# A change to a kernel

A Trainium2 kernel in raw Bass. Each change is traced through the code before it is run; then its result is given, and at the end why.

## The inputs

From the reference program:

~~~python
kernel_name = 'mk_cond_seq_d1_seqx_r4_3995c1'
~~~

The reference program's inputs, by name, type and shape:

~~~text
x: float32 [8, 512, 256]
cond_2048: float32 [8, 512]
mask_BxS_ff1: float32 [8, 512]
L0_cond_norm_w: float32 [256]
L0_cond_norm_b: float32 [256]
L0_cond_q_w: float32 [256, 256]
L0_cond_q_b: float32 [256]
L0_cond_k_w: float32 [256, 256]
L0_cond_k_b: float32 [256]
L0_cond_v_w: float32 [256, 256]
L0_cond_v_b: float32 [256]
L0_cond_emb_w: float32 [512, 512]
L0_cond_emb_b: float32 [512]
L0_cond_sb_norm_w: float32 [256]
L0_cond_sb_norm_b: float32 [256]
L0_cond_out_w: float32 [256, 256]
L0_cond_out_b: float32 [256]
~~~

## The kernel

This version passes the check below. Parts that the changes do not touch are left out, as marked.

~~~python
from contextlib import ExitStack
import concourse.bass as bass
from concourse import mybir
F32 = mybir.dt.float32
BF16 = mybir.dt.bfloat16
ALU = mybir.AluOpType
ACT = mybir.ActivationFunctionType
AXIS_X = mybir.AxisListType.X
P = 128
B, T, D = 8, 512, 256
HEADS = 16
HD = D // HEADS
TE = 512
EPS = 1e-5
MASKED = 1000000.0
CH = T // P
KD = D // P
KE = TE // P
GH = 4
NG = HEADS // GH
GC = GH * HD
STEPS = NG * CH
UNITS = STEPS * GH
MAX_LEAD = 6
PAIRS = GH // 2
P_SLOTS = 4
ST_BANKS = 2
# ... lines 28 to 30 left out
ROWS_PROD = 3 * HD
# ... lines 32 to 34 left out
VW = 32
# ... lines 36 to 42 left out
A, Z, AZ = (0,), (1,), (0, 1)
JOBS = {
    0: ("proj", 3, 0, Z), 1: ("outp", 1, -2, A), 2: ("outp", 1, -2, Z),
    3: ("proj", 0, 1, A), 4: ("proj", 0, 1, Z), 5: ("vproj", 0, 1, A), 6: ("vproj", 0, 1, Z),
    7: ("proj", 1, 1, A), 8: ("proj", 1, 1, Z), 9: ("vproj", 1, 1, A), 10: ("vproj", 1, 1, Z),
    11: ("proj", 2, 1, A), 12: ("proj", 2, 1, Z), 13: ("outp", 0, -1, A), 14: ("outp", 0, -1, Z),
    15: ("proj", 3, 1, A),
}
FIRST_JOBS = {1: ("xturn", 0, 1, AZ), 2: ("xturn", 1, 1, AZ), 3: ("proj", 0, 1, AZ), 5: ("vproj", 0, 1, AZ),
              6: ("proj", 1, 1, AZ), 7: ("vproj", 1, 1, AZ), 8: ("proj", 2, 1, AZ), 15: ("proj", 3, 1, A)}
SIDE = {0: ("xturn", 0, 1), 1: ("yturn", 3, -1), 2: ("xturn", 1, 1), 5: ("yturn", 0, 0), 7: ("hturn", 0, -1),
        9: ("yturn", 1, 0), 10: ("hturn", 1, -1), 13: ("yturn", 2, 0)}
LAST_JOBS = {0: ("proj", 3, 0, Z), 1: ("outp", 1, -2, A), 2: ("outp", 1, -2, Z)}
LAST_SIDE = {1: ("yturn", 3, -1), 5: ("yturn", 0, 0), 6: ("hturn", 0, -1), 7: ("hturn", 1, -1),
             9: ("yturn", 1, 0), 13: ("yturn", 2, 0)}
# ... lines 58 to 64 left out
LATE = {(2, 1): ("proj", 3, 0), (6, 1): ("proj", 0, 1), (11, 1): ("hturn", 0, -1), (10, 1): ("proj", 1, 1),
        (12, 0): ("hturn", 1, -1), (14, 1): ("proj", 2, 1)}
LATE_FIRST = {(11, 0): ("proj", 1, 1), (14, 1): ("proj", 2, 1)}
X_STAT = {(11, 0): (0,), (11, 2): (1,), (12, 2): (2,), (13, 1): (3,), (15, 0): (4,)}
Y_STAT = {(2, 2): (0,), (3, 0): (1,), (3, 2): (2,), (4, 0): (3, 4)}
X_STAT_FIRST = 5
TURN_STEP = 8
EMBEDDING = {(0, 13): 0, (0, 14): 1, (1, 1): 2, (1, 2): 3}
EMBEDDING_LOADS = (0, 1, 2, 3, 5, 6, 7, 9, 10)
WARM_FIRST = {2: 5, 8: 4}
# ... lines 75 to 81 stand in the diff
    kind, i, db = table[step][0:3]
    return (kind, i, b + db) + table[step][3:]
def of_loop(b, first, middle, last):
    return first if isinstance(b, int) and b == -1 else last if isinstance(b, int) and b == B - 1 else middle
def wide(b, t):
    return isinstance(b, int) and b == B - 1 and t >= WIDE_STEP
def short(b, t):
    return isinstance(b, int) and b == B - 1 and t >= SHORT_STEP
def job_at(b, step):
    if step < 0:
        b, step = b - 1, step + STEPS
    return work_at(of_loop(b, FIRST_JOBS, JOBS, LAST_JOBS), b, step)
def side_at(b, step):
    if step < 0:
        b, step = b - 1, step + STEPS
    return work_at(of_loop(b, {}, SIDE, LAST_SIDE), b, step)
# ... lines 98 to 104 left out
def exists(batch):
    return not isinstance(batch, int) or 0 <= batch < B
def job_exists(kind, b, db):
    if isinstance(b, int) and b == B and kind in ("hturn", "outp"):
        return False
    return exists(b + db)
def wait(engine, semaphore, count):
    if not isinstance(count, int) or count > 0:
        engine.wait_ge(semaphore, count)
def wait_apart(engine, met, semaphore, count):
    if not isinstance(count, int):
        engine.wait_ge(met, 1)
    wait(engine, semaphore, count)
def attention_layer(nc, x, cond, mask, norm_w, norm_b, q_w, q_b, k_w, k_b, v_w, v_b,
                    emb_w, emb_b, sb_w, sb_b, out_w, out_b, out):
    with ExitStack() as ctx:
# ... lines 121 to 124 left out
        def sem(name):
            return ctx.enter_context(nc.semaphore(name))
        w_qk = sb("w_qk", [P, KD, NG, 2 * GC])
        w_v = sb("w_v", [P, KD, D])
        w_o = sb("w_o", [P, KD, D])
        w_e = sb("w_e", [P, KE, 2 * D])
# ... lines 131 to 136 left out
        vb_row = sb("vb_row", [P, D])
        ob_row = sb("ob_row", [P, D])
        ident = sb("ident", [P, P])
        exponent = sb("exponent", [P, CH])
# ... lines 141 to 156 left out
        x_in = sb("x_in", [P, CH, D])
        spacer = sb("spacer", [P, 1])
# ... lines 159 to 163 left out
        x_norm = sb("x_norm", [P, CH, D])
# ... lines 165 to 168 left out
        q_rows = sb("q_rows", [P, NG, GH, T], BF16)
        k_rows = sb("k_rows", [P, NG, GH, T], BF16)
        negmax = sb("negmax", [P, 2, GH * CH])
        max_parts = sb("max_parts", [GH * CH, 2, 2, P], BF16)
        v_plain = sb("v_plain", [P, CH, D])
        v_biased = sb("v_biased", [P, CH, GC])
        v_rows = sb("v_rows", [P, CH, HEADS, VW])
        probs = sb("probs", [P, P_SLOTS, GH, T])
        y_t = sb("y_t", [P, T])
        y_recip = sb("y_recip", [P, CH, GH])
        y = sb("y", [P, CH, D])
        y_stats = sb("y_stats", [P, CH, 6])
        y_mv = sb("y_mv", [P, CH, 2])
        y_last_stats = sb("y_last_stats", [P, CH, 2, 6])
        y_negmean = sb("y_negmean", [P, CH])
        y_vareps = sb("y_vareps", [P, CH])
        y_rstd = sb("y_rstd", [P, CH])
        y_norm = sb("y_norm", [P, CH, D])
        h_tanh = sb("h_tanh", [P, KD, T])
        h_lin = sb("h_lin", [P, KD, T])
        h_t = sb("h_t", [P, KD, T])
        last_warm = sb("last_warm", [P, 1])
        x_res = sb("x_res", [P, CH, D])
        out_sb = sb("out_sb", [P, CH, D])
        st_ps = [psum(f"st_ps{i}", [P, T]) for i in range(ST_BANKS)]
        mx_ps = [psum(f"mx_ps{i}", [P, 2, T]) for i in range(PAIRS)]
        pv_ps = psum("pv_ps", [P, T])
        job_ps = psum("job_ps", [P, T])
        qk_dram = nc.dram_tensor("qk_dram", (NG, COPIES, HD, 2 * GH, T), BF16, kind="Internal").ap()
# ... lines 198 to 218 left out
        mask_col_ready = sem("mask_col_ready")
        silu_ready = sem("silu_ready")
        cond_turned = sem("cond_turned")
        cond_ready = sem("cond_ready")
        emb_ready = sem("emb_ready")
        emb_loaded = sem("emb_loaded")
        maskp_ready = sem("maskp_ready")
        setup_chain = sem("setup_chain")
        pool_chain = sem("pool_chain")
# ... lines 228 to 233 stand in the diff
        last_out = sem("last_out")
        max_ready = sem("max_ready")
        st_ready = sem("st_ready")
        pv_done = sem("pv_done")
        turned = {k: sem(f"{k}_done") for k in ("proj", "yturn", "cturn", "xturn", "hturn", "outp", "vproj")}
        max_done = sem("max_done")
        exp_done = sem("exp_done")
        full_ready = sem("full_ready")
        part0_ready = sem("part0_ready")
# ... lines 243 to 251 left out
        recip_ready = sem("recip_ready")
        y_ready = sem("y_ready")
        x_bn = sem("x_bn")
        y_bn = sem("y_bn")
# ... lines 256 to 258 left out
        y_stat_ready = sem("y_stat_ready")
        y_rstd_ready = sem("y_rstd_ready")
# ... lines 261 to 266 left out
        h_ready = sem("h_ready")
# ... lines 268 to 273 left out
        def emptied(kind, i, batch):
            if kind == "proj":
                return full_ready, NG * batch + i + 1
            if kind == "yturn":
                return y_ready, NG * batch + i + 1
            of = {"xturn": xt_ready, "vproj": v_plain_ready, "hturn": h_lin_ready, "outp": out_ready}[kind]
            return of, 2 * batch + i + 1
        first_ps = {("xturn", 0): job_ps[:, :], ("xturn", 1): mx_ps[0][:, 0, :], ("proj", 0): mx_ps[0][:, 1, :],
                    ("vproj", 0): mx_ps[1][:, 0, :], ("proj", 1): mx_ps[1][:, 1, :], ("vproj", 1): job_ps[:, :],
                    ("proj", 2): st_ps[0][:, :], ("proj", 3): job_ps[:, :]}
        def job_bank(kind, i, b):
            return first_ps[kind, i] if isinstance(b, int) and b == -1 else job_ps[:, :]
        def side_bank(b, t):
            return job_ps[:, :] if short(b, t) else mx_ps[0][:, 0, :]
        def bank_freed(t, b):
            if isinstance(b, int) and b == -1:
# ... lines 290 to 292 left out
            for back in range(t - 1, t - STEPS, -1):
                if isinstance(b, int) and b == 0 and back < 0:
# ... lines 295 to 306 left out
        last_ps = [[mx_ps[i][:, k, :] for k in range(KD)] for i in range(2)]
        last_out_ps = [st_ps[0], pv_ps, job_ps, st_ps[1]]
        late_out_ps = [job_ps, st_ps[1]]
        wide_ps = [st_ps[0][:, :], st_ps[1][:, :], mx_ps[1][:, 0, :], mx_ps[1][:, 1, :]]
        def st_bank(b, t, h):
            return wide_ps[h] if wide(b, t) else st_ps[h % ST_BANKS][:, :]
        def in_prologue(batch, i):
            return isinstance(batch, int) and batch == 0 and i < NG - 1
        def last_body(b):
            return isinstance(b, int) and b == B
        def copies(i, side, own, rest):
            heads = slice(side * GH + PAIRS * own, side * GH + PAIRS * (own + 1))
            of = qk_dram[i, rest:rest + PARTS, :, heads, :].rearrange("s l h t -> l s (h t)")
            return of if side == 0 else of[:, ::-1]
        def fill_rows(engine, i, half, own):
            at = HALF * half + PARTS
            heads = slice(PAIRS * own, PAIRS * (own + 1))
            filled = own_filled[i] if half == own else rest_filled[i]
            for side, rows in enumerate((q_rows, k_rows)):
                engine.dma_start(rows[at:at + ROWS_PROD, i, heads, :].rearrange("p h t -> p (h t)"),
                                 copies(i, side, own, half != own)).then_inc(filled, 16)
        def fill_halves(engine, i, halves, n):
            engine.wait_ge(copies_saved, 16 * PARTS * (n + 1))
            for half in halves:
                fill_rows(engine, i, half, half)
            engine.wait_ge(rest_saved, 16 * (n + 1))
            for half in halves:
                fill_rows(engine, i, half, 1 - half)
        def max_row(g, part):
            return q_rows[ROW_MAX + part:ROW_MAX + part + 1, g, :, :].rearrange("p h (c t) -> p (h c) t", t=P)
        block = ctx.enter_context(nc.Block())
        @block.tensor
        def _(pe):
            def keep_warm(ps, count):
                for _ in range(count):
                    pe.matmul(ps[:, :], warm_in[:, 0:P], warm_in[:, :], start=True, stop=True)
            pe.wait_ge(warm_ready, 1)
            keep_warm(pv_ps, 8)
            pe.wait_ge(consts_ready, 1)
            pe.wait_ge(mask_loaded, 16)
            for c in range(CH):
                mm = pe.transpose(st_ps[0][:, c * B:(c + 1) * B], mask_in[:, c * P:(c + 1) * P], ident[0:B, 0:B])
            mm.then_inc(mask_turned, 1)
            keep_warm(pv_ps, WARM_MASK)
            def turn_cond():
                pe.wait_ge(silu_ready, 1)
                for k in range(KE):
                    mm = pe.transpose(st_ps[1][:, k * B:(k + 1) * B], cond_silu[:, k * P:(k + 1) * P], ident[0:B, 0:B])
                mm.then_inc(cond_turned, 1)
            def embedding(m):
# ... lines 357 to 362 left out
                for k in range(KE):
                    mm = pe.matmul(job_ps[:, m * B:(m + 1) * B], w_e[:, k, m * P:(m + 1) * P], cond_t[:, k, :],
                                   start=(k == 0), stop=(k == KE - 1))
                mm.then_inc(emb_ready, 1)
            def max_quad(b, t):
                ahead = t + MAX_LEAD
                mb, step = (b, ahead) if ahead < STEPS else (b + 1, ahead - STEPS)
# ... lines 370 to 374 left out
                first = isinstance(mb, int) and mb == 0
                for j in range(PAIRS):
                    if first and step == 0:
# ... lines 378 to 383 left out
                    wait(pe, max_done, PAIRS * (STEPS * mb + step - 1) + j + 1)
                    if j == 0 and side_at(b, t - 1) and not short(b, t - 1):
                        wait(pe, *emptied(*side_at(b, t - 1)))
# ... lines 387 to 389 left out
                    for half in range(2):
                        base, h = HALF * half, PAIRS * half + j
                        pe.matmul(mx_ps[j][:, half, :], q_rows[base:base + ROWS_MX, g, h, c * P:(c + 1) * P],
                                  k_rows[base:base + ROWS_MX, g, h, :], start=True, stop=True,
                                  tile_position=(base, 0)).then_inc(max_ready, 1)
                    if first:
                        keep_warm(pv_ps, WARM_MAX.get((step, j), 0))
            def max_turn(b, t):
# ... lines 398 to 400 left out
                pe.wait_ge(max_done, PAIRS * CH * (NG * d + i + 1))
                pe.transpose(mx_ps[1][0:GH * CH, 0, 0:P], negmax[:, i % 2, :], ident[:, :]).then_inc(turned["cturn"], 1)
            def st_unit(b, t, h):
# ... lines 404 to 406 left out
                if c == 0 and h == 0:
                    pe.wait_ge(rest_filled[g], REST_DMAS * 16 * (b + 1))
                    pe.wait_ge(max_filled[g], 2 * 16 * (b + 1))
                    if isinstance(b, int) and b == 0 and g == 0:
                        pe.wait_ge(cond_ready, 1)
                        pe.wait_ge(part0_ready, NG - 1)
                u = GH * t + h
                if wide(b, t) and t > WIDE_STEP:
                    pe.wait_ge(exp_done, UNITS * b + u - GH + 1)
                elif wide(b, t) and h >= ST_BANKS:
                    pe.wait_ge(max_done, PAIRS * STEPS * B)
# ... lines 418 to 422 left out
            def pv_step(b, t):
                b, t = (b, t - 1) if t else (b - 1, STEPS - 1)
                if not exists(b):
                    return
                g, c = t // CH, t % CH
                if c == 0:
                    pe.wait_ge(v_ready, NG * b + g + 1)
                    wait(pe, yt_ready, NG * b + g)
                pe.wait_ge(exp_done, UNITS * b + GH * (t + 1))
                for h in range(GH):
# ... lines 433 to 451 stand in the diff
                        for c in range(2):
                            mm = pe.transpose(last_ps[half][k][:, c * P:(c + 1) * P],
                                              y_norm[:, 2 * half + c, k * P:(k + 1) * P], ident[:, :])
                        mm.then_inc(last_turned, 1)
                for half in range(2):
                    if half == 1:
                        pe.wait_ge(out_ready, 2 * (B - 1))
                    for k in range(KD):
                        pe.wait_ge(last_h, KD * half + k + 1)
                        for c in range(2):
                            tok = (2 * half + c) * P
                            mm = pe.matmul(last_out_ps[2 * half + c][:, 0:D], h_t[:, k, tok:tok + P], w_o[:, k, :],
                                           start=(k == 0), stop=(k == KD - 1))
                            if k == KD - 1:
                                mm.then_inc(last_chunk, 1)
            def turn_x(ps, i, d):
                pe.wait_ge(x_norm_ready, CH * (d + 1))
                for c in range(CH):
                    mm = pe.transpose(ps[:, c * P:(c + 1) * P], x_norm[:, c, i * P:(i + 1) * P], ident[:, :])
                return mm
            def job(t, b):
                if not job_at(b, t):
                    return
                kind, i, d, halves = job_at(b, t)
# ... lines 476 to 478 left out
                if isinstance(b, int) and (b, t - 1) in EMBEDDING:
                    pe.wait_ge(setup_chain, 6 + EMBEDDING[b, t - 1] + 1)
                if kind == "proj":
                    if isinstance(d, int) and d == 0 and i == 0:
                        pe.wait_ge(qk_loaded, QK_DMAS * 16)
                    pe.wait_ge(xt_ready, KD * (d + 1))
                    for k in halves:
                        mm = pe.matmul(ps, w_qk[:, k, i, :], x_norm_t[:, k, :], start=(k == 0), stop=(k == KD - 1))
                elif kind == "vproj":
                    if isinstance(d, int) and d == 0:
                        pe.wait_ge(v_loaded, V_DMAS * 16)
                    pe.wait_ge(xt_ready, KD * (d + 1))
                    for c in halves:
                        tok = (2 * i + c) * P
                        for k in range(KD):
                            mm = pe.matmul(ps[:, c * D:(c + 1) * D], x_norm_t[:, k, tok:tok + P], w_v[:, k, :],
                                           start=(k == 0), stop=(k == KD - 1))
                elif kind == "xturn":
                    turn_x(ps, i, d).then_inc(turned["xturn"], 1)
                    return
                else:
                    pe.wait_ge(h_ready, KD * (d + 1))
                    for c in halves:
                        tok = (2 * i + c) * P
                        for k in range(KD):
                            mm = pe.matmul(ps[:, c * D:(c + 1) * D], h_t[:, k, tok:tok + P], w_o[:, k, :],
                                           start=(k == 0), stop=(k == KD - 1))
                if 1 in halves:
                    mm.then_inc(turned[kind], 1)
            def side(t, b):
                if not side_at(b, t):
                    return
                kind, i, d = side_at(b, t)
                ps = side_bank(b, t)
                if isinstance(b, int):
                    for back in range(t - 1, t - STEPS, -1):
                        if side_at(b, back):
                            wait(pe, *emptied(*side_at(b, back)))
# ... lines 517 to 520 left out
                mb, step = (b, ahead) if ahead < STEPS else (b + 1, ahead - STEPS)
                if not exists(mb):
                    mb, step = B - 1, STEPS - 1
                if not short(b, t):
                    pe.wait_ge(max_done, PAIRS * (STEPS * mb + step) + 1)
                if kind == "yturn":
                    pe.wait_ge(yt_ready, NG * d + i + 1)
                    for c in range(CH):
                        mm = pe.transpose(ps[:, c * P:(c + 1) * P], y_t[:, c * P:(c + 1) * P], ident[:, :])
                elif kind == "xturn":
                    mm = turn_x(ps, i, d)
                else:
                    pe.wait_ge(y_norm_ready, CH * (d + 1))
                    for c in range(CH):
                        mm = pe.transpose(ps[:, c * P:(c + 1) * P], y_norm[:, c, i * P:(i + 1) * P], ident[:, :])
                mm.then_inc(turned[kind], 1)
            def body(b):
                for t in range(STEPS):
# ... lines 539 to 544 left out
                        st_unit(b, t, 3)
                    pv_step(b, t)
                    if not short(b, t):
                        max_quad(b, t)
                    if not wide(b, t):
                        st_unit(b, t, 2)
                        st_unit(b, t, 3)
                    if short(b, t):
                        max_turn(b, t)
                        max_quad(b, t)
# ... lines 555 to 566 stand in the diff
                        keep_warm(pv_ps, WARM_FIRST[t])
                if last_body(b):
                    last_rows()
            run(pe, body)
        @block.scalar
        def _(act):
            act.wait_ge(cond_loaded, 16)
            act.activation(cond_tanh[:, :], cond_in[:, :], ACT.Tanh, scale=0.5).then_inc(tanh_ready, 1)
            act.wait_ge(norm_loaded, 2 * 16)
            def exp_unit(b, t, h):
                if not exists(b):
                    return
                u = GH * t + h
                if h == 0:
                    wait(act, pv_done, STEPS * b + t - P_SLOTS + 1)
                act.wait_ge(st_ready, UNITS * b + u + 1)
                act.activation(probs[:, t % P_SLOTS, h, :], st_bank(b, t, h), ACT.Exp).then_inc(exp_done, 1)
            def read_job(b, t, half):
# ... lines 585 to 588 left out
                if kind == "proj" and half == 1:
# ... lines 590 to 596 left out
                elif half == 1:
                    return
                elif kind == "proj":
                    act.wait_ge(turned["proj"], NG * d + i + 1)
# ... lines 601 to 604 left out
                elif kind == "vproj":
                    act.wait_ge(turned["vproj"], 2 * d + i + 1)
                    wait(act, v_biased_ready, NG * d)
                    act.copy(v_plain[:, 2 * i:2 * i + 2, :], ps.rearrange("p (c f) -> p c f", f=D)
                             ).then_inc(v_plain_ready, 1)
            def read_xturn(ps, i, d):
                act.wait_ge(turned["xturn"], KD * d + i + 1)
                wait(act, turned["proj"], NG * d)
                act.activation(x_norm_t[:, i, :], ps, ACT.Identity, bias=nb_col[:, i:i + 1],
                               scale=nw_col[:, i:i + 1]).then_inc(xt_ready, 1)
            def read_side(b, t):
                if not side_at(b, t):
                    return
                kind, i, d = side_at(b, t)
                if kind == "xturn":
                    read_xturn(mx_ps[0][:, 0, :], i, d)
                elif kind == "hturn":
                    act.wait_ge(turned["hturn"], KD * d + i + 1)
                    act.wait_ge(mod_ready, d + 1)
                    wait(act, h_ready, KD * d)
                    act.activation(h_lin[:, i, :], side_bank(b, t), ACT.Identity, bias=mod_now[:, 1, i:i + 1],
                                   scale=mod_now[:, 0, i:i + 1]).then_inc(h_lin_ready, 1)
            def tanh_of_h(b, t):
                of = of_loop(b, {}, TANH, LAST_TANH)
                if t not in of or not side_at(b, of[t]):
                    return
                _, i, d = side_at(b, of[t])
# ... lines 632 to 641 left out
            def load_embedding(n):
                with nc.allow_non_contiguous_dma(reason="small vectors, once"):
                    loads = [(w_e[:, k, :], emb_w[k * P:(k + 1) * P, :]) for k in range(KE)]
                    loads += [(sbw_col[:, :], sb_w.rearrange("(k p) -> p k", p=P)),
                              (sbb_col[:, :], sb_b.rearrange("(k p) -> p k", p=P)),
                              (eb_col[:, :], emb_b.rearrange("(k p) -> p k", p=P)),
                              (ob_row[:, :], out_b.rearrange("(a n) -> a n", a=1).broadcast_to((P, D))),
                              (w_o[:, :, :], out_w.rearrange("(k p) n -> p k n", p=P))]
                    assert len(loads) == len(EMBEDDING_LOADS) == EMB_DMAS
                    dst, src = loads[n]
                    act.dma_start(dst, src).then_inc(emb_loaded, 16)
            def yt_copy(b, t):
                n = t // CH - 1
                b, g = (b, n) if n >= 0 else (b - 1, NG - 1)
                if not exists(b):
# ... lines 657 to 662 stand in the diff
                    exp_unit(b, t, 0)
                    exp_unit(b, t, 1)
                    read_job(b, t - 1, 1)
                    tanh_of_h(b, t)
                    if t % CH == 0:
                        yt_copy(b, t)
                    if isinstance(b, int) and b == 0 and t in EMBEDDING_LOADS:
                        load_embedding(EMBEDDING_LOADS.index(t))
                    exp_unit(b, t, 2)
# ... lines 672 to 674 left out
                if isinstance(b, int) and b == -1:
                    place_first_max()
                if last_body(b):
                    last_rows()
            def last_rows():
                act.activation(last_warm[:, :], eb_col[:, 0:1], ACT.Silu)
                act.wait_ge(turned["outp"], 2 * (B - 1))
                for half in range(2):
                    at = half * 2 * P
                    for k in range(KD):
                        act.wait_ge(last_turned, KD * half + k + 1)
                        act.activation(h_t[:, k, at:at + 2 * P], last_ps[half][k][:, 0:2 * P], ACT.Silu,
# ... lines 687 to 691 left out
        def _(dve):
            dve.memset(warm_in[:, :].bitcast(F32), 0.0).then_inc(warm_ready, 1)
            dve.memset(k_rows[0:HALF + P // 4, 0:NG // 2, :, :].bitcast(F32), TWO_ONES).then_inc(k_preset, 1)
            def mask_rows():
                dve.wait_ge(mask_loaded, 16)
                dve.tensor_scalar(mask_bias[:, :], mask_in[:, :], -1.0, MASKED, ALU.add, ALU.mult).then_inc(setup_chain, 1)
# ... lines 698 to 708 left out
                dve.tensor_copy(mask_col[:, :, :], st_ps[0][:, 0:CH * B].rearrange("p (c b) -> p c b", b=B)
                                ).then_inc(mask_col_ready, 1)
            def silu_of_cond():
                dve.wait_ge(tanh_ready, 1)
                dve.scalar_tensor_tensor(cond_tanh[:, :], cond_tanh[:, :], 1.0, cond_in[:, :], ALU.add, ALU.mult
                                         ).then_inc(setup_chain, 1)
                dve.wait_ge(setup_chain, 6)
                dve.tensor_scalar(cond_silu[:, :], cond_tanh[:, :], 0.5, None, ALU.mult).then_inc(silu_ready, 1)
# ... lines 717 to 723 left out
            def read_embedding(half):
                dve.wait_ge(emb_ready, KD * (half + 1))
                for m in range(KD * half, KD * (half + 1)):
                    dve.tensor_scalar(emb_t[:, m, :], job_ps[:, m * B:(m + 1) * B], eb_col[:, m:m + 1],
                                      1.0 if m < KD else 0.0, ALU.add, ALU.add).then_inc(setup_chain, 1)
            def mix_embedding():
                dve.wait_ge(setup_chain, 6 + 2 * KD)
                for k in range(KD):
                    dve.tensor_scalar(mod_full[:, 0, k, :], emb_t[:, k, :], sbw_col[:, k:k + 1], None, ALU.mult)
                    dve.scalar_tensor_tensor(mod_full[:, 1, k, :], emb_t[:, k, :], sbb_col[:, k:k + 1], emb_t[:, KD + k, :],
                                             ALU.mult, ALU.add).then_inc(setup_chain, 1)
                dve.wait_ge(setup_chain, 6 + 3 * KD)
                dve.tensor_scalar(mod_half[:, :, :, :], mod_full[:, :, :, :], 0.5, None, ALU.mult).then_inc(setup_done, 1)
            def max_pair(b, t, j):
                ahead = t + MAX_LEAD
                mb, step = (b, ahead) if ahead < STEPS else (b + 1, ahead - STEPS)
# ... lines 740 to 742 left out
                if c == 0 and j == 0:
                    wait(dve, turned["cturn"], NG * mb + g - 1)
                dve.wait_ge(max_ready, 2 * (PAIRS * (STEPS * mb + step) + j + 1))
                by_pair = negmax[:, g % 2, :].rearrange("p (a j c) -> p a j c", a=2, c=CH)
                dve.tensor_reduce(by_pair[:, :, j, c], mx_ps[j][:, :, :], AXIS_X, ALU.max, negate=True).then_inc(max_done, 1)
            def stats(src, raw, c, ready):
                dve.bn_stats(raw[:, c, :], src[:, c, :]).then_inc(ready, 1)
            def moments(raw, mv, negmean, vareps, bn, ready, d):
                dve.wait_ge(bn, CH * (2 * d + 1))
                dve.memset(spacer[:, :], 0.0)
                for c in range(CH):
                    dve.bn_aggr(mv[:, c, :], raw[:, c, :]).then_inc(bn, 1)
                dve.wait_ge(bn, CH * (2 * d + 2))
                dve.tensor_scalar(negmean[:, :], mv[:, :, 0], -1.0, None, ALU.mult)
                dve.tensor_scalar(vareps[:, :], mv[:, :, 1], EPS, None, ALU.add).then_inc(ready, 1)
            def half_norm(src, dst, negmean, rstd, rstd_ready, norm_ready, d):
                dve.wait_ge(rstd_ready, d + 1)
                for c in range(1, CH):
                    dve.tensor_scalar(dst[:, c, :], src[:, c, :], negmean[:, c:c + 1], rstd[:, c:c + 1],
                                      ALU.add, ALU.mult).then_inc(norm_ready, 1)
            def split_max(b, t):
                if not turn_at(b, t):
                    return
                i, d = turn_at(b, t)
                ps, n = mx_ps[1][0:GH * CH, 0, 0:P], NG * d + i
                dve.wait_ge(turned["cturn"], n + 1)
                if not isinstance(d, int) or n >= 2:
                    lap, slot = (d, i - 2) if i >= 2 else (d - 1, i - 2 + NG)
                    dve.wait_ge(max_filled[slot], 2 * 16 * (lap + 1))
                dve.tensor_copy(max_parts[:, i % 2, 0, :], ps).then_inc(split_chain, 1)
                dve.wait_ge(split_chain, n + 1)
# ... lines 774 to 780 stand in the diff
                    wait(dve, y_ready, NG * d + i)
                    dve.reciprocal(y_recip[:, :, :], by_head[:, :, :, HD]).then_inc(recip_ready, 1)
                    dve.wait_ge(recip_ready, NG * d + i + 1)
                    wait(dve, y_norm_ready, CH * d)
                    dve.tensor_tensor(y[:, :, i * GC:(i + 1) * GC].rearrange("p c (h l) -> p c h l", l=HD),
                                      by_head[:, :, :, 0:HD],
                                      y_recip[:, :, :].unsqueeze(3).broadcast_to((P, CH, GH, HD)),
                                      ALU.mult).then_inc(y_ready, 1)
                if job_at(b, t) and job_at(b, t)[0] == "outp" and 1 in job_at(b, t)[3]:
                    _, i, d, _ = job_at(b, t)
                    dve.wait_ge(turned["outp"], 2 * d + i + 1)
                    dve.wait_ge(res_ready, d + 1)
                    wait(dve, out_saved, 2 * 16 * d)
                    dve.tensor_tensor(out_sb[:, 2 * i:2 * i + 2, :], job_ps[:, :].rearrange("p (c f) -> p c f", f=D),
                                      x_res[:, 2 * i:2 * i + 2, :], ALU.add).then_inc(out_ready, 1)
            def late_job(b, t, place):
# ... lines 797 to 804 left out
                elif kind == "hturn":
                    dve.wait_ge(h_tanh_ready, KD * d + i + 1)
                    wait(dve, turned["outp"], 2 * d)
                    dve.scalar_tensor_tensor(h_t[:, i, :], h_tanh[:, i, :], 1.0, h_lin[:, i, :], ALU.add, ALU.mult
                                             ).then_inc(h_ready, 1)
# ... lines 810 to 817 left out
            def y_stat(d, at):
                if at == 0:
                    dve.wait_ge(y_ready, NG * (d + 1))
                    wait(dve, y_norm_ready, CH * d)
                if at < CH:
                    stats(y, y_stats, at, y_bn)
                else:
                    moments(y_stats, y_mv, y_negmean, y_vareps, y_bn, y_stat_ready, d)
            def stats_at(b, t, place):
                first = isinstance(b, int) and b == -1
                if exists(b + 2) and not first:
                    for at in X_STAT.get((t, place), ()):
                        x_stat(b + 2, at)
                if first and (t, place) == (X_STAT_FIRST, 0):
                    for at in range(CH + 1):
                        x_stat(1, at)
# ... lines 834 to 844 stand in the diff
                dve.wait_ge(out_saved, 2 * 16 * (B - 2))
# ... lines 846 to 867 stand in the diff
                    dve.wait_ge(last_chunk, c + 1)
                    dve.tensor_tensor(x_norm[:, c, :], last_out_ps[c][:, 0:D], x_in[:, c, :],
                                      ALU.add).then_inc(last_out, 1)
            def body(b):
                if isinstance(b, int) and b == -1:
                    for at in range(CH + 1):
                        x_stat(0, at)
                    half_norm(x_in, x_norm, x_negmean, x_rstd, x_rstd_ready, x_norm_ready, 0)
                    mask_rows()
# ... lines 877 to 879 left out
                for t in range(STEPS):
                    if isinstance(b, int) and EMBEDDING.get((b, t - 1)) in (1, 3):
# ... lines 882 to 885 left out
                    split_max(b, t)
                    max_pair(b, t, 0)
                    late_job(b, t, 1)
                    stats_at(b, t, 1)
                    max_pair(b, t, 1)
                    late_job(b, t, 2)
                    stats_at(b, t, 2)
                    if t == 3 and isinstance(b, int) and b == 1:
                        mix_embedding()
# ... lines 895 to 902 stand in the diff
        @block.gpsimd
        def _(pool):
            pool.memset(ident[:, :], 1.0).then_inc(pool_chain, 1)
            pool.memset(exponent[:, :], -0.5)
            pool.memset(zero[:, :], 0.0).then_inc(pool_chain, 1)
            pool.wait_ge(pool_chain, 2)
            pool.affine_select(ident[:, :], ident[:, :], pattern=[[-1, P]], compare_op=ALU.is_equal, fill=0.0,
                               base=0, channel_multiplier=1).then_inc(consts_ready, 1)
            pool.wait_ge(consts_ready, 1)
            def preset_q(first):
                groups, done = slice(first, first + 2), 3 * first // 2
                pool.memset(q_rows[0:HALF + P // 4, groups, :, :].bitcast(F32), 0.0).then_inc(q_preset, 1)
                pool.wait_ge(q_preset, done + 1)
                pool.memset(q_rows[0:P // 4, groups, 0:PAIRS, :].bitcast(F32), TWO_ONES).then_inc(q_preset, 1)
                pool.wait_ge(q_preset, done + 2)
                pool.memset(q_rows[HALF:HALF + P // 4, groups, PAIRS:GH, :].bitcast(F32), TWO_ONES).then_inc(q_preset, 1)
                pool.wait_ge(q_preset, done + 3)
# ... lines 920 to 923 left out
            def preset_v():
                pool.memset(v_rows[:, :, :, :], 0.0).then_inc(pool_chain, 1)
                pool.wait_ge(pool_chain, 3)
                pool.memset(v_rows[:, :, :, HD:HD + 1], 1.0).then_inc(pool_chain, 1)
                pool.wait_ge(pool_chain, 4)
            def root(vareps, rstd, stat_ready, rstd_ready, d):
                pool.wait_ge(stat_ready, d + 1)
                pool.tensor_tensor(rstd[:, :], vareps[:, :], exponent[:, :], ALU.pow).then_inc(rstd_ready, 1)
            def scale(src, dst, negmean, rstd, rstd_ready, norm_ready, d, chunks):
                wait_apart(pool, consts_ready, rstd_ready, d + 1)
                for c in range(chunks):
# ... lines 935 to 945 stand in the diff
                if not exists(b + db):
                    return
                n = NG * (b + db) + i
                if not in_prologue(b + db, i):
                    pool.wait_ge(full_ready, n + 1)
                    wait(pool, copies_saved, 16 * PARTS * n)
                    pool.tensor_tensor(qk_parts[:, 0, :], qk_full[:, :], zero[:, :].broadcast_to((P, T)), ALU.add
                                       ).then_inc(part0_ready, 1)
                pool.wait_ge(part0_ready, n + 1)
# ... lines 955 to 964 left out
            def values(b, g):
# ... lines 966 to 970 left out
                pool.tensor_tensor(v_biased[:, :, :], v_plain[:, :, g * GC:(g + 1) * GC],
                                   vb_row[:, g * GC:(g + 1) * GC].unsqueeze(1).broadcast_to((P, CH, GC)),
                                   ALU.add).then_inc(v_biased_ready, 1)
                pool.wait_ge(v_biased_ready, n + 1)
                wait(pool, pv_done, STEPS * (b - 1) + CH * (g + 1))
                pool.tensor_tensor(v_rows[:, :, g * GH:(g + 1) * GH, 0:HD],
                                   v_biased[:, :, :].rearrange("p c (h l) -> p c h l", l=HD),
                                   mask_now[:, :].unsqueeze(2).unsqueeze(3).broadcast_to((P, CH, GH, HD)),
                                   ALU.mult).then_inc(v_ready, 1)
            def x_norms(d, chunks):
                wait(pool, turned["xturn"], KD * d)
                root(x_vareps, x_rstd, x_stat_ready, x_rstd_ready, d)
                scale(x_in, x_norm, x_negmean, x_rstd, x_rstd_ready, x_norm_ready, d, chunks)
            def body(b):
                if isinstance(b, int) and b == -1:
# ... lines 986 to 990 left out
                if exists(b + 1):
                    if isinstance(b, int) and b == -1:
# ... lines 993 to 996 left out
                if exists(b - 1):
                    if not last_body(b):
                        wait(pool, turned["hturn"], KD * (b - 1))
                        root(y_vareps, y_rstd, y_stat_ready, y_rstd_ready, b - 1)
                        scale(y, y_norm, y_negmean, y_rstd, y_rstd_ready, y_norm_ready, b - 1, CH)
                if not (isinstance(b, int) and b == -1):
                    take_rest(b, 0, 1)
                    take_part2(b, 0, 1)
                if exists(b - 1):
                    wait(pool, h_lin_ready, KD * (b - 1))
                    if isinstance(b, int) and b == 1:
# ... lines 1008 to 1010 left out
                if last_body(b):
                    pool.tensor_tensor(x_in[:, :, :], x_in[:, :, :],
                                       ob_row[:, :].unsqueeze(1).broadcast_to((P, CH, D)), ALU.add).then_inc(res_ready, 1)
                elif exists(b - 1):
                    pool.wait_ge(res_loaded, 16 * b)
                    pool.tensor_tensor(x_res[:, :, :], x_res[:, :, :],
                                       ob_row[:, :].unsqueeze(1).broadcast_to((P, CH, D)), ALU.add).then_inc(res_ready, 1)
                if isinstance(b, int) and b == B - 1:
                    for i in range(KD):
                        pool.wait_ge(h_tanh_ready, KD * (B - 2) + i + 1)
                        pool.wait_ge(turned["outp"], 2 * (B - 2))
                        pool.tensor_tensor(h_tanh[:, i, :], h_tanh[:, i, :], h_lin[:, i, :], ALU.mult).then_inc(h_mixed, 1)
                        pool.wait_ge(h_mixed, i + 1)
                        pool.tensor_tensor(h_t[:, i, :], h_tanh[:, i, :], h_lin[:, i, :], ALU.add).then_inc(h_ready, 1)
                if last_body(b):
# ... lines 1026 to 1028 left out
                if isinstance(b, int) and b == -1:
# ... lines 1030 to 1041 left out
        def _(sp):
# ... lines 1043 to 1046 left out
            with nc.allow_non_contiguous_dma(reason="small vectors, once"):
# ... lines 1048 to 1051 left out
                loads = [(w_qk[:, k, :, n * GC:(n + 1) * GC], w[k * P:(k + 1) * P, :].rearrange("p (g c) -> p g c", c=GC))
                         for k in range(KD) for n, w in enumerate((q_w, k_w))]
                for n, src in enumerate((q_b, k_b)):
                    loads.append((qkb_col[n * GC:(n + 1) * GC, :], src.rearrange("(g c) -> c g", c=GC)))
# ... lines 1056 to 1059 left out
                sp.dma_start(vb_row[:, :], v_b.rearrange("(a n) -> a n", a=1).broadcast_to((P, D))).then_inc(v_loaded, 16)
# ... lines 1061 to 1064 left out
            def spread(b, i, db):
                d, n = b + db, NG * (b + db) + i
                def save(copy, part, ready):
                    sp.wait_ge(ready, n + 1)
                    sp.dma_start(qk_dram[i, copy].rearrange("l h t -> h l t"), qk_parts[:, part, :]
                                 ).then_inc(rest_saved if copy == PARTS else copies_saved, 16)
                first = isinstance(d, int) and d == 0
# ... lines 1072 to 1075 left out
                if exists(d):
                    save(2, 1, part1_ready)
                    save(3, 2, part2_ready)
                    if first and i == 0:
# ... lines 1080 to 1082 left out
                    if first and i == 2:
                        sp.wait_ge(k_preset, 2)
                        sp.wait_ge(q_preset, 6)
                    for half in range(2):
                        sp.dma_start(k_rows[HALF * half:HALF * half + PARTS, i, PAIRS * half:PAIRS * (half + 1), :],
                                     mask_dram[bass.ds(d, 1)].rearrange("a s t -> (a s) t").unsqueeze(1).broadcast_to(
                                         (PARTS, PAIRS, T))).then_inc(own_filled[i], 16)
                if exists(d):
                    fill_halves(sp, i, range(1 if first and i < 2 else 2), n)
            def place_max(b, i):
# ... lines 1093 to 1096 left out
                for part in range(1 if isinstance(d, int) and d == 0 and g == 0 else 2):
                    sp.dma_start(max_row(g, part), max_parts[:, g % 2, part:part + 1, :]).then_inc(max_filled[g], 16)
# ... lines 1099 to 1102 left out
            def body(b):
                spread(b, 3, 0)
                if exists(b - 2) and not last_body(b):
                    save_out(b - 2, 1)
                if exists(b - 1) and not last_body(b):
# ... lines 1108 to 1110 left out
                if exists(b + 2) and not (isinstance(b, int) and b == -1):
# ... lines 1112 to 1115 left out
                if exists(b - 1) and not (isinstance(b, int) and b >= B - 1):
# ... lines 1117 to 1120 left out
            for first, stop in ((0, 2), (2, 3)):
                sp.wait_ge(last_out, stop)
                sp.dma_start(batch_of(out_dram, B - 1)[:, first:stop, :], x_norm[:, first:stop, :]).then_inc(out_saved, 16)
# ... lines 1124 to 1127 left out
def kernel(**inputs):
# ... lines 1129 to 1138 left out
    args.append(nc.dram_tensor("out_0", (B, T, D), F32, kind="ExternalOutput").ap())
# ... lines 1140 to 1142 left out
~~~

## The check

Each version is built for the chip and then run in the instruction-level simulator with its race detector on. The run must end, and the outputs must be finite and agree with the reference within bounds. A version can fail by a data race, a semaphore race, a deadlock, NaN or inf, wrong values, a read of memory that it has not written, or a refusal by the build. The simulator fills memory that was never written with NaN and refuses most reads of bytes that still belong to an earlier tile.

## Change 1, to the kernel above

~~~diff
--- before.py
+++ after.py
@@ -75,7 +75,6 @@
 WARM_MASK = 12
 WARM_MAX = {(0, 0): 3, (0, 1): 3, (1, 0): 3, (1, 1): 3, (2, 0): 3, (2, 1): 3, (3, 0): 3, (3, 1): 6,
             (4, 0): 3, (4, 1): 3, (5, 0): 3, (6, 0): 3}
-WARM_LAST = 6
 def work_at(table, b, step):
     if step not in table or not job_exists(table[step][0], b, table[step][2]):
         return None
@@ -228,6 +227,8 @@
         split_chain = sem("split_chain")
         setup_done = sem("setup_done")
         last_norm = [sem(f"last_norm{i}") for i in range(2)]
+        last_yt = sem("last_yt")
+        last_y = sem("last_y")
         last_turned = sem("last_turned")
         last_h = sem("last_h")
         last_chunk = sem("last_chunk")
@@ -433,19 +434,27 @@
                     mm = pe.matmul(pv_ps[VW * h:VW * (h + 1), :], v_rows[:, c, g * GH + h, :], probs[:, t % P_SLOTS, h, :],
                                    start=(c == 0), stop=(c == CH - 1), tile_position=(0, VW * h), skip_group_check=True)
                 mm.then_inc(pv_done, 1)
-            def late_out(i, halves):
-                if i == 0 and 0 in halves:
-                    pe.wait_ge(h_ready, KD * (B - 1))
-                    pe.wait_ge(y_ready, NG * (B - 1) + NG - 1)
-                for c in halves:
-                    tok = (2 * i + c) * P
-                    for k in range(KD):
-                        mm = pe.matmul(late_out_ps[i][:, c * D:(c + 1) * D], h_t[:, k, tok:tok + P], w_o[:, k, :],
-                                       start=(k == 0), stop=(k == KD - 1))
-                if 1 in halves:
-                    mm.then_inc(turned["outp"], 1)
+            def late_out(i, c, features):
+                tok = (2 * i + c) * P
+                for k in features:
+                    mm = pe.matmul(late_out_ps[i][:, c * D:(c + 1) * D], h_t[:, k, tok:tok + P], w_o[:, k, :],
+                                   start=(k == 0), stop=(k == KD - 1))
+                return mm
+            def last_yturn():
+                pe.wait_ge(h_ready, KD * (B - 1))
+                pe.wait_ge(y_ready, NG * B - 1)
+                late_out(0, 0, range(1))
+                pe.wait_ge(max_done, PAIRS * STEPS * B)
+                for half in range(2):
+                    pe.wait_ge(last_yt, half + 1)
+                    for c in range(2 * half, 2 * half + 2):
+                        mm = pe.transpose(last_ps[0][half][:, c * P:(c + 1) * P], y_t[:, c * P:(c + 1) * P], ident[:, :])
+                    mm.then_inc(last_y, 1)
+                late_out(0, 0, range(1, KD))
+                late_out(0, 1, range(KD)).then_inc(turned["outp"], 1)
+                late_out(1, 0, range(KD))
+                late_out(1, 1, range(KD)).then_inc(turned["outp"], 1)
             def last_rows():
-                keep_warm(st_ps[0], WARM_LAST)
                 for half in range(2):
                     pe.wait_ge(last_norm[half], 2)
                     for k in range(KD):
@@ -555,12 +564,11 @@
                     job(t, b)
                     if isinstance(b, int) and (b, t) in EMBEDDING:
                         embedding(EMBEDDING[b, t])
-                    if last_body(b) and t == 0:
-                        late_out(0, A)
+                    if last_body(b):
+                        if t == 1:
+                            last_yturn()
+                        continue
                     side(t, b)
-                    if last_body(b) and t == 1:
-                        late_out(0, Z)
-                        late_out(1, AZ)
                     if isinstance(b, int) and b == -1 and t == TURN_STEP:
                         turn_cond()
                     if isinstance(b, int) and b == -1 and t in WARM_FIRST:
@@ -657,6 +665,11 @@
                     return
                 act.wait_ge(pv_done, STEPS * b + CH * (g + 1))
                 wait(act, turned["yturn"], NG * b + g)
+                if last_body(b):
+                    for half in range(2):
+                        tok = slice(2 * P * half, 2 * P * (half + 1))
+                        act.copy(y_t[:, tok], pv_ps[:, tok]).then_inc(last_yt, 1)
+                    return
                 act.copy(y_t[:, :], pv_ps[:, :]).then_inc(yt_ready, 1)
             def body(b):
                 for t in range(STEPS):
@@ -774,7 +787,7 @@
                 dve.tensor_tensor(max_parts[:, i % 2, 1, :], ps, max_parts[:, i % 2, 0, :],
                                   ALU.subtract).then_inc(max_split, 1)
             def read_job(b, t):
-                if side_at(b, t) and side_at(b, t)[0] == "yturn":
+                if side_at(b, t) and side_at(b, t)[0] == "yturn" and not last_body(b):
                     _, i, d = side_at(b, t)
                     by_head = side_bank(b if t >= 0 else b - 1, t if t >= 0 else t + STEPS).rearrange("p (c h w) -> p c h w", h=GH, w=VW)
                     dve.wait_ge(turned["yturn"], NG * d + i + 1)
@@ -834,11 +847,34 @@
                 if exists(b - 1) and not last_body(b):
                     for at in Y_STAT.get((t, place), ()):
                         y_stat(b - 1, at)
-            def last_stats(part):
-                dve.wait_ge(y_ready, NG * (B - 1) + NG - 1 + part)
-                first, stop = ((0, D - GC), (D - GC, D))[part]
+            def last_stats():
+                dve.wait_ge(y_ready, NG * B - 1)
                 for c in range(CH):
-                    dve.bn_stats(y_last_stats[:, c, part, :], y[:, c, first:stop]).then_inc(y_bn, 1)
+                    dve.bn_stats(y_last_stats[:, c, 0, :], y[:, c, 0:D - GC]).then_inc(y_bn, 1)
+            def last_half(half):
+                chunks = slice(2 * half, 2 * half + 2)
+                by_head = last_ps[0][half][:, :].rearrange("p (c h w) -> p c h w", h=GH, w=VW)[:, chunks]
+                dve.wait_ge(last_y, half + 1)
+                dve.reciprocal(y_recip[:, chunks, :], by_head[:, :, :, HD]).then_inc(recip_ready, 1)
+                dve.wait_ge(recip_ready, NG * B + half)
+                dve.tensor_tensor(y[:, chunks, D - GC:D].rearrange("p c (h l) -> p c h l", l=HD), by_head[:, :, :, 0:HD],
+                                  y_recip[:, chunks, :].unsqueeze(3).broadcast_to((P, 2, GH, HD)), ALU.mult).then_inc(y_ready, 1)
+                dve.wait_ge(y_ready, NG * B + half)
+                done = 2 * CH * (B - 1) + CH + CH * half
+                for c in range(2 * half, 2 * half + 2):
+                    dve.bn_stats(y_last_stats[:, c, 1, :], y[:, c, D - GC:D]).then_inc(y_bn, 1)
+                dve.wait_ge(y_bn, done + 2)
+                dve.memset(spacer[:, :], 0.0)
+                for c in range(2 * half, 2 * half + 2):
+                    dve.bn_aggr(y_mv[:, c, :], y_last_stats[:, c, :, :].rearrange("p a s -> p (a s)")).then_inc(y_bn, 1)
+                dve.wait_ge(y_bn, done + CH)
+                dve.tensor_scalar(y_negmean[:, chunks], y_mv[:, chunks, 0], -1.0, None, ALU.mult)
+                dve.tensor_scalar(y_vareps[:, chunks], y_mv[:, chunks, 1], EPS, None, ALU.add).then_inc(y_stat_ready, 1)
+            def last_norm_half(half):
+                dve.wait_ge(y_rstd_ready, B + half)
+                c = 2 * half + 1
+                dve.tensor_scalar(y_norm[:, c, :], y[:, c, :], y_negmean[:, c:c + 1], y_rstd[:, c:c + 1],
+                                  ALU.add, ALU.mult).then_inc(last_norm[half], 1)
             def late_sum(i):
                 dve.wait_ge(turned["outp"], 2 * (B - 2) + i + 1)
                 dve.wait_ge(res_ready, B - 1)
@@ -846,22 +882,12 @@
                 dve.tensor_tensor(out_sb[:, 2 * i:2 * i + 2, :], late_out_ps[i][:, :].rearrange("p (c f) -> p c f", f=D),
                                   x_res[:, 2 * i:2 * i + 2, :], ALU.add).then_inc(out_ready, 1)
             def last_rows():
-                done = 2 * CH * (B - 1)
-                dve.wait_ge(y_bn, done + 2 * CH)
-                dve.memset(spacer[:, :], 0.0)
-                for c in range(CH):
-                    dve.bn_aggr(y_mv[:, c, :], y_last_stats[:, c, :, :].rearrange("p a s -> p (a s)")).then_inc(y_bn, 1)
-                dve.wait_ge(y_bn, done + 3 * CH)
-                dve.tensor_scalar(y_negmean[:, :], y_mv[:, :, 0], -1.0, None, ALU.mult)
-                dve.tensor_scalar(y_vareps[:, :], y_mv[:, :, 1], EPS, None, ALU.add).then_inc(y_stat_ready, 1)
-                late_sum(0)
-                dve.wait_ge(y_rstd_ready, B)
+                last_half(0)
+                last_half(1)
                 dve.wait_ge(turned["hturn"], KD * (B - 1))
                 for half in range(2):
-                    c = 2 * half + 1
-                    dve.tensor_scalar(y_norm[:, c, :], y[:, c, :], y_negmean[:, c:c + 1], y_rstd[:, c:c + 1],
-                                      ALU.add, ALU.mult).then_inc(last_norm[half], 1)
-                late_sum(1)
+                    last_norm_half(half)
+                    late_sum(half)
                 dve.wait_ge(res_ready, B)
                 dve.wait_ge(turned["xturn"], KD * B)
                 for c in range(CH):
@@ -895,8 +921,8 @@
                     if t == TURN_STEP - 1 and isinstance(b, int) and b == -1:
                         dve.wait_ge(cond_turned, 1)
                         dve.tensor_copy(cond_t[:, :, :], st_ps[1][:, 0:KE * B].rearrange("p (k b) -> p k b", b=B)).then_inc(cond_ready, 1)
-                    if last_body(b) and 0 < t < 3:
-                        last_stats(t - 1)
+                    if last_body(b) and t == 1:
+                        last_stats()
                 if last_body(b):
                     last_rows()
             run(dve, body, B - 2)
@@ -935,11 +961,12 @@
                     pool.tensor_scalar(dst[:, c, :], src[:, c, :], negmean[:, c:c + 1], rstd[:, c:c + 1],
                                        ALU.add, ALU.mult).then_inc(norm_ready, 1)
             def last_norms():
-                pool.wait_ge(y_stat_ready, B)
-                pool.tensor_tensor(y_rstd[:, :], y_vareps[:, :], exponent[:, :], ALU.pow).then_inc(y_rstd_ready, 1)
-                pool.wait_ge(y_rstd_ready, B)
                 for half in range(2):
-                    c = 2 * half
+                    chunks, c = slice(2 * half, 2 * half + 2), 2 * half
+                    pool.wait_ge(y_stat_ready, B + half)
+                    pool.tensor_tensor(y_rstd[:, chunks], y_vareps[:, chunks], exponent[:, chunks], ALU.pow
+                                       ).then_inc(y_rstd_ready, 1)
+                    pool.wait_ge(y_rstd_ready, B + half)
                     pool.tensor_scalar(y_norm[:, c, :], y[:, c, :], y_negmean[:, c:c + 1], y_rstd[:, c:c + 1],
                                        ALU.add, ALU.mult).then_inc(last_norm[half], 1)
             def take_rest(b, i, db):
~~~

### Trace

1. The diff, hunk by hunk.
 - `WARM_LAST` goes.
 - Semaphores `last_yt` and `last_y` are added.
 - PE: `late_out` takes a chunk and a feature range. `last_yturn` is new: it uses `job_ps`, `st_ps[1]`, both banks of `mx_ps[0]`, `y_t`, `h_t`. `keep_warm(st_ps[0], ...)` goes.
 - PE `body`: the last body calls `last_yturn` at t = 1 and skips `side`.
 - ACT `yt_copy`: a branch copies `pv_ps` to `y_t` in two halves, raising `last_yt`.
 - DVE `read_job`: no yturn read in the last body.
 - `last_half`, `last_norm_half`, `last_rows`: work by halves on `y_recip`, `y`, `y_last_stats`, `y_mv`, `y_negmean`, `y_vareps`, `y_norm`; `last_stats` takes all chunks at once.
 - DVE `body`: `last_stats()` runs at t = 1 only.
 - Pool `last_norms`: root and scale by halves.

2. `WARM_LAST`: its only printed use, the `keep_warm` in PE `last_rows`, leaves with it. It wrote `st_ps[0]`, which no one read there. This closes.

3. PE bank reuse in `last_yturn`. Is `job_ps` free when `late_out(0, 0, range(1))` starts? The waits before it are `h_ready` at KD*7 = 14 and `y_ready` at NG*8 - 1 = 31. The latest users of `job_ps` or `mx_ps[0]` in body 7 are the hturns of batch 6 (t = 6, 7) and yturn 2 (t = 13). The first are consumed before `h_ready` reaches 14, the second is read by DVE as `y_ready` reaches 31. `max_done` at 2*16*8 = 256 covers the max reads of `mx_ps[0]`. `st_ps[1]` is covered by `pv_step(8, 0)`, which waits `exp_done` at 64*7 + 64 = 512. The removed `side` waits (the `y_ready` one and the `max_done` one) thus have their counterparts.

4. Accumulation in `job_ps`. Does the split group survive? k = 0 has start on columns 0..255, then the transposes go to `mx_ps[0]`, another bank, then k = 1 accumulates. The start for c = 1 comes after that group has ended. The Trainium skill's PSUM page says `first_mm` clears only its own 2 KiB bank in the written quadrants, so the partial sum holds.

5. DVE and Pool counts. 
 - `y_bn`: 7 batches * 8 = 56, `last_stats` gives 60. Half 0: `done` = 56 + 4 = 60, two stats 62, two aggregates 64 = `done + CH`. Half 1: 64, 66, 68. 
 - `recip_ready`: 31 before, then 32 and 33 against NG*B + half. 
 - `y_ready`: 32, 33 likewise. 
 - `y_stat_ready`: 7, then 8 and 9 against B + half; `y_rstd_ready` the same. 
 - `turned["outp"]`: 12 after batch 5, then 13, 14, as `late_sum` and ACT expect. 
 All agree.

6. Operands. `by_head` for half 1 takes chunks 2:4 of `mx_ps[0][:, 1, :]`, columns 256..511, which the transposes of c = 2, 3 write. The reciprocal is [P, 2, 4] on both sides. The multiply has one PSUM input and one SBUF input, legal for VectorE. While PE writes the second bank, DVE reads the first, so no bank is shared.

7. DVE `read_job` guard. Could it also drop yturn 2 of batch 7, read at a negative t? Its call is left out, but `Y_STAT` puts a wait on `y_ready` for NG*(d+1) at (2, 2), and yturn 3 sits at t = 1; a read later than step 2 would block the DVE's own queue behind that wait. So the lag is at most one step, yturn 2 at 13 is read within body 7, and `y_ready` does reach 31.

8. Who raises `last_yt`? PE does `pe.wait_ge(last_yt, half + 1)` with half = 0, so 1 is needed. The only printed increment is in `yt_copy`, under `if last_body(b):`. The function begins:
 `n = t // CH - 1`
 `b, g = (b, n) if n >= 0 else (b - 1, NG - 1)`
 `if not exists(b):` then return. 
 The test `last_body(b)`, `isinstance(b, int) and b == B`, therefore sees the rebound b.

9. Trips of `yt_copy` by hand. 
 - Body 8, t = 0: n = -1, so b becomes 7 and g = 3. `exists(7)` holds. ACT waits `pv_done` at 16*7 + 4*4 = 128, then `turned["yturn"]` at 31. `last_body(7)` is 7 == 8, false. The old line runs: the whole `y_t` is copied and `yt_ready` goes to 32. 
 - Body 8, t = 4: n = 0, b stays 8, `exists(8)` is 0 <= 8 < 8, false, so it returns ahead of the branch. t = 8 and 12 do the same. 
 - Body 7, t = 4, 8, 12: b = 7, false. Body 7, t = 0: b = 6, false. Body -1 returns at once. 
 Is another line hidden between? The diff's context begins with the `return` of the `exists` test and goes straight to the `pv_done` wait, so nothing there restores b. The branch is dead code.

10. Consequence. `last_yt` stays 0. PE opens the `job_ps` group, passes `max_done`, and stops at `last_yt` >= 1. `last_y` stays 0, so DVE stops in `last_half(0)` at its first wait. Pool waits for `y_stat_ready` 8 with 7 there. ACT `last_rows` waits for `turned["outp"]` 14 with 12 there. SP waits for `out_ready` 13 with 12 there. No engine left can raise `last_yt`, since ACT is past its last call of `yt_copy`.

11. The rest of the new path (`last_norms`, `last_norm_half`, `late_sum`) is never reached past those waits; its halves touch disjoint columns.

12. Weighing. Steps 2 to 7 turned up no fault before this point, and the new matmul that does run writes a bank already released. Step 9 holds on every schedule: the half copies never execute and PE waits for ever. The forecast is a hang in the last body, with no earlier race or wrong read.

Verdict before the run: it deadlocks (chance of passing: 3 in 100).

### Result

The version deadlocked.

~~~text
DeadlockException: Deadlock detected!
simulate(): machine quiescent with 56 timeline(s) still parked — deadlock:
  core 0 I-2220: parked on SemWait { wait: SyncWait { sync_type: semaphore, id: 142, ant_name: Some("last_yt"), wait_mode: sem_ge_imm, wait_value: Some(1), wait_reg: None }, receive_overhead_ns: 29 }
  core 0 I-3247: parked on SemWait { wait: SyncWait { sync_type: semaphore, id: 156, ant_name: Some("outp_done"), wait_mode: sem_ge_imm, wait_value: Some(14), wait_reg: None }, receive_overhead_ns: 4 }
  core 0 I-4366: parked on SemWait { wait: SyncWait { sync_type: semaphore, id: 143, ant_name: Some("last_y"), wait_mode: sem_ge_imm, wait_value: Some(1), wait_reg: None }, receive_overhead_ns: 7 }
[cut]
~~~

## Trying a fix

Steps 8 to 10 found this fault: the message's I-2220 is PE's first `last_yt` wait in `last_yturn`, while `outp_done` 14 (ACT) and `last_y` 1 (DVE) only follow from it. The test must recognise the rebound pair, batch B - 1 with group NG - 1.

~~~diff
--- before.py
+++ after.py
@@ -666,5 +666,5 @@
                 act.wait_ge(pv_done, STEPS * b + CH * (g + 1))
                 wait(act, turned["yturn"], NG * b + g)
-                if last_body(b):
+                if last_body(b + 1) and g == NG - 1:
                     for half in range(2):
                         tok = slice(2 * P * half, 2 * P * (half + 1))
~~~

The new test holds only in body 8 at t = 0, where b is 7 and g is 3; groups 0 to 2 of batch 7 keep `yt_ready`. That count now ends at 31, the most `pv_step` asks for. The half path has never run, so a race there could still show. The counts of steps 3 to 6 agree, and PE reuses `mx_ps[0]` only after `last_norm`, behind both DVE reads. Chance of passing: 88 in 100.

The patched version passed the check.

The run confirms that the half copies execute and that the counts and banks behind them hold in the simulator; the patched version was not run on a chip. The patch cures the fault: the shifted pair now selects the branch in body 8 at t = 0. It adds no wait and gives up no part of the change. The printed code shows no second place with this slip.

## Why change 1 failed

The rule comes from the code: a Python int that `exists` admits lies in 0 to 7 and cannot equal B, and `last_body` is false for a value that is not an int. Before the change `yt_copy` had no such test: the same call raised `yt_ready`, on which PE's `side` waited.

A chip would hang too (not run): the Trainium skill's hang page lists unsatisfiable semaphore waits as a cause.

The trace in hindsight. Steps 8 and 9 decided it, and step 10 foresaw all three printed waits.

Step 7 rested on a left-out call of `read_job`. The first result settles its doubt, because PE stands at `last_yt`, behind its `y_ready` wait at 31. Pool's stop in step 10 rests on a left-out call of `last_norms`, and SP's stop at `out_ready` rests on left-out lines and is not among the printed waits. The patched version shows that the simulator accepts the counts and banks of steps 3 to 6; it settles nothing for the chip.

To carry over. When a branch for the last trip is added inside a helper that shifts its batch index first, evaluate the condition with the shifted value for each call, and confirm that the increments of the new semaphore that are reached add up to the largest count that a wait asks for.
